# A change to a kernel

A Trainium2 kernel in raw Bass. Each change is traced through the code before it is run; then its result is given, and at the end why.

## The inputs

The reference program's inputs, by name, type and shape:

~~~text
x: float32 [1250, 768]
src: int32 [41250]
dst: int32 [41250]
L0_gnn_W1: float32 [1024, 768]
L0_gnn_att_src1: float32 [8, 128]
L0_gnn_att_dst1: float32 [8, 128]
L0_gnn_b1: float32 [1024]
L0_gnn_W2: float32 [768, 1024]
L0_gnn_att_src2: float32 [1, 768]
L0_gnn_att_dst2: float32 [1, 768]
L0_gnn_b2: float32 [768]
L0_ffn_phi: float32 [4, 1024, 768]
L0_ffn_w1: float32 [4, 768, 384]
L0_ffn_b1: float32 [4, 384]
L0_ffn_w2: float32 [4, 384, 768]
L0_ffn_b2: float32 [4, 768]
~~~

## The kernel

This version passes the check below. Parts that the changes do not touch are left out, as marked.

~~~python
import itertools
import math
import numpy as np
import concourse.bass as bass
from concourse import mybir
F32 = mybir.dt.float32
F16 = mybir.dt.float16
I32 = mybir.dt.int32
ALU = mybir.AluOpType
ACT = mybir.ActivationFunctionType
AX_X = mybir.AxisListType.X
ds = bass.ds
P = 128
N = 1250
NT = -(-N // P)
NP = NT * P
# ... lines 17 to 20 left out
D = 768
KD = D // P
HEADS = 8
C1 = HEADS * P
KC = C1 // P
EXPERTS = 4
SLOTS = 1024
HID = 384
KH = HID // P
ST = EXPERTS * SLOTS // P
STE = SLOTS // P
HALF = N // 2
BANK = 512
# ... lines 34 to 42 left out
STRIP = 32
STRIPS = P // STRIP
NO_NODE = 4095
MASK = 1e30
NONE = 2.0 ** -25
NONE_TIMES = MASK / 17.0
# ... lines 49 to 54 stand in the diff
    ((0, 0, 0, 3),), ((0, 0, 3, 2),), ((0, 0, 5, 3),), ((0, 0, 8, 2),), ((1, 0, 0, 3),), ((1, 0, 3, 4),),
)
S_NORM = 256.0
S_WEIGHT = 1024.0
S_ACT = 32.0
S_PROB = 4096.0
S_COMB = 1.0
S_TURN = 64.0
def at_least(eng, sem, value):
    if not isinstance(value, int) or value > 0:
        eng.wait_ge(sem, value)
def split_product(eng, out, lhs, rhs, first, last):
    (lh, ll), (rh, rl) = lhs, rhs
    eng.matmul(out, lh, rh, start=first, stop=False, skip_group_check=True)
    eng.matmul(out, lh, rl, start=False, stop=False, skip_group_check=True)
    return eng.matmul(out, ll, rh, start=False, stop=last, skip_group_check=True)
# ... lines 71 to 82 left out
        self.end, self.n = nc.sbuf_usable_end, 0
# ... lines 84 to 90 left out
def build(nc, x, edges, w1t, att1, gb1, w2t, att2, gb2, phi, fw1, fb1, fw2, fb2, out):
    mem = Memory(nc)
    taken = []
    def sem(name):
        taken.append(nc.alloc_semaphore(name=name))
        return taken[-1]
# ... lines 97 to 101 left out
    const = constants(nc, mem, sem)
    scratch = {
        "a1": nc.dram_tensor("a1_rows", [HEADS * NT, P], F32).ap(),
        "inv": nc.dram_tensor("inv_rows", [HEADS * len(DST_CHUNKS), BANK], F32).ap(),
        "a2": nc.dram_tensor("a2_rows", [2, NP], F32).ap(),
        "row_max": nc.dram_tensor("row_max_rows", [NT, P], F32).ap(),
        "logits": nc.dram_tensor("logits_t", [ST, P, N], F32).ap(),
        "x1": nc.dram_tensor("x1", [NP, D], F32).ap(),
# ... lines 110 to 114 left out
    mem.at = after_xw - NT * NP * 4
    ln_c = mem("ln_c", [P, NT, NP], F32)
    assert mem.at == after_xw
    mem.at = after_xw - NT * NP * 4
# ... lines 119 to 122 left out
    mem.at = after_xw + 2 * NP * 2
# ... lines 124 to 130 left out
    mem.at = temps
    in_s, in_bias = sem("in_s"), sem("in_bias")
    first_stage(nc, mem, early, sem, const, x, edges, w1t, att1, w2t, att2, gb1, h, nad1, scratch["a1"], s_row1,
                in_s, bias_col, in_bias, v2, ln_c)
    assert early.at <= after_xw
    mem.at = temps
    attend_heads(nc, mem, sem, const, ln_c, h, h1, nad1, s_row1, in_s, bias_col, in_bias, scratch["a1"],
                 scratch["inv"])
    new_part()
    mem.at = after_xw
# ... lines 141 to 144 left out
    mem.at = after_h1
    z = [mem(f"z_{q}", [P, NT, D], F16) for q in ("hi", "lo")]
    in_phi = [sem(f"in_phi{i}") for i in range(2)]
    ph_hi, ph_lo = sem("ph_hi"), sem("ph_lo")
    phf, ph, after_phi = second_layer(nc, mem, sem, const, ln_c, pt, h1t, z, v2, x2t, xw, w2t, fw1, gb2, x,
                                      scratch["a2"], scratch["x1"], phi, in_phi, ph_hi, ph_lo)
# ... lines 151 to 157 stand in the diff
    mem.at = base
# ... lines 159 to 165 stand in the diff
    mem.at = after_top
# ... lines 167 to 173 stand in the diff
    assert mem.at <= end_running
# ... lines 175 to 187 stand in the diff
    picks = mem("picks", [P, EXPERTS, EXPERTS], F32)
    one = mem("one", [P, 1], F32)
    ones = mem("ones", [P, P], F32)
    eps = mem("eps", [P, 1], F32)
    none = mem("none", [P, 1], F32)
    iota = mem("iota", [P, NP], F16)
    zeros = mem("zeros", [P, BANK], F16)
    filled, made = sem("const_filled"), sem("const_made")
    with nc.Block() as block:
        @block.gpsimd
        def _(eng):
            eng.memset(ident[:, :], 0.0).then_inc(filled, 1)
            eng.memset(picks[:, :, :], 0.0).then_inc(filled, 1)
            eng.memset(one[:, :], 1.0).then_inc(made, 1)
            eng.memset(ones[:, :], 1.0).then_inc(made, 1)
            eng.memset(eps[:, :], 1e-5).then_inc(made, 1)
            eng.memset(none[:, :], NONE).then_inc(made, 1)
            eng.memset(zeros[:, :], 0.0).then_inc(made, 1)
            eng.iota(iota[:, :], [[1, NP]], base=0, channel_multiplier=0,
                     allow_small_or_imprecise_dtypes=True).then_inc(made, 1)
            eng.wait_ge(filled, 2)
            eng.affine_select(out=ident[:, :], in_=ident[:, :], compare_op=ALU.not_equal, fill=1.0,
                              base=0, pattern=[[-1, P]], channel_multiplier=1).then_inc(made, 1)
            eng.affine_select(out=picks[:, :, :], in_=picks[:, :, :], compare_op=ALU.not_equal,
                              fill=1.0, base=0, pattern=[[1, EXPERTS], [-1, EXPERTS]],
                              channel_multiplier=0).then_inc(made, 1)
            eng.wait_ge(made, 8)
    return {"ident": ident, "picks": picks, "one": one, "ones": ones, "eps": eps, "none": none, "iota": iota, "zeros": zeros}
def first_stage(nc, mem, early, sem, const, rows, edges, w1t, att1, w2t, att2, bias, h, nad, a_rows, s_row, in_s,
                bias_col, in_bias, v2, ln_c):
    XS, XT, RING, PIECE = 4, 3, 3, 6
# ... lines 219 to 221 left out
    MOST = NT * -(-ET // GROUP)
    assert len(ON_DVE) == PIECES and PIECES % RING == 0
    early_at = early.at
    xs = early("xs", [P, XS, D], F32)
# ... lines 226 to 235 left out
    wt = [mem(f"wt_{q}", [P, KD, C1], F16) for q in ("hi", "lo")]
    after_wt = mem.at
    mem.at = wt_at
# ... lines 239 to 242 left out
    mem.at = after_wt - PIECE * HALF_PADDED * 2 // 32 * 32
# ... lines 244 to 246 left out
    mem.at = after_rows
    number = mem("number", [P, 3, N], F32)
    after_one = mem.at
    mem.at = after_wt
# ... lines 251 to 253 left out
    mem.at = after_one
# ... lines 255 to 258 left out
    dev, inv, rstd = (mem(n, [P, NT], F32) for n in ("dev", "inv", "rstd"))
# ... lines 260 to 273 left out
    mem.at = at_tiles
    minus_dst = mem("minus_dst", [P, ETP], F32)
    assert mem.at <= after_tiles
    mem.at = after_tiles
    tiles = mem("tiles", [P, NT], F16)
    ends = mem("ends", [P, 2 * NT], F32)
    top = mem("top", [2 * NT, 1], F32)
# ... lines 281 to 292 left out
    wt_hi, wt_lo = sem("fs_wt_hi"), sem("fs_wt_lo")
# ... lines 294 to 297 left out
    in_edges, iotas, pads, casts, prep = (
        sem("fs_in_edges"), sem("fs_iotas"), sem("fs_pads"), sem("fs_casts"), sem("fs_prep"))
# ... lines 300 to 376 left out
        def _(eng):
            eng.memset(level[:, :], LEVEL[0]).then_inc(levels, 1)
            eng.memset(minus_level[:, :], -LEVEL[1]).then_inc(levels, 1)
            eng.iota(up[:, :], [[1, ET]], base=1, channel_multiplier=0,
                     allow_small_or_imprecise_dtypes=True).then_inc(iotas, 1)
            eng.iota(down[:, :], [[-1, ET]], base=ET, channel_multiplier=0,
                     allow_small_or_imprecise_dtypes=True).then_inc(iotas, 1)
            eng.iota(tiles[:, :], [[1, NT]], base=0, channel_multiplier=0,
                     allow_small_or_imprecise_dtypes=True).then_inc(iotas, 1)
            eng.wait_ge(iotas, 3)
            eng.wait_ge(levels, 2)
            eng.wait_ge(casts, 7)
            for tile in range(3):
                eng.memset(number[:, tile, :], 0.0).then_inc(cleared, 1)
            eng.wait_ge(cleared, 3)
            eng.memset(number[:, 0, 0:1], 0.0).then_inc(number_ready, 2)
# ... lines 393 to 531 left out
            def finish(j):
                eng.wait_ge(ln_ready, j + 1)
                eng.scalar_tensor_tensor(ln_c[:, j, 0:N], lns[:, j % 2, :], NONE_TIMES, lns[:, j % 2, :],
                                         ALU.mult, ALU.min).then_inc(out_ready, 1)
# ... lines 536 to 689 left out
            def product(t):
                eng.wait_ge(x_lo, t + 1)
                if t >= 2:
                    eng.wait_ge(weighted_ready, t - 1)
                    eng.wait_ge(h_read, t - 1)
                for k in range(KD):
                    if t == 0:
                        eng.wait_ge(wt_lo, k + 1)
                    for c in range(2):
                        cols = slice(c * BANK, (c + 1) * BANK)
                        mm = split_product(eng, h_out(t)[:, cols], [q[:, t % XT, k, :] for q in xt],
                                           [q[:, k, cols] for q in wt], k == 0, k == KD - 1)
                mm.then_inc(h_done, 1)
# ... lines 703 to 755 left out
    STEPS = HEADS * NT
    RING = 3
# ... lines 758 to 760 left out
    top, neg_top, den, scaled, factor = (
        mem(n, [P, STEPS], F32) for n in ("top", "neg_top", "den", "scaled", "factor"))
    inv = mem("inv", [P, 2, BANK], F32)
# ... lines 764 to 767 left out
    pads, bias_ready = sem("at_pads"), sem("at_bias")
    relu_ready, base_ready, q_ready = sem("at_relu"), sem("at_base"), sem("at_q")
    neg_ready, p_ready, p_turned = sem("at_neg"), sem("at_p"), sem("at_pt")
# ... lines 771 to 824 left out
        def _(eng):
            eng.memset(q[:, :, N:NP], 0.0).then_inc(pads, 1)
            for k in range(STEPS):
                head, j = divmod(k, NT)
                eng.wait_ge(in_s, 16 * (head + 1))
                if k >= 2:
                    eng.wait_ge(q_ready, k - 1)
                eng.tensor_tensor(base[:, k % 2, 0:N], s_row[:, head % 2, 0:N], ln_c[:, j, 0:N], ALU.add)\
                   .then_inc(base_ready, 1)
# ... lines 834 to 929 left out
                        eng.tensor_scalar(spread[:, i * P:(i + 1) * P], const["ident"][:, :],
                                          factor[:, head * NT + a + i:head * NT + a + i + 1], None, ALU.mult)\
# ... lines 932 to 969 left out
def second_layer(nc, mem, sem, const, ln_c, pt, h1t, z, v2, x2t, xw, w2t, fw1, bias, x_in, a_rows, x_out, phi,
                 in_phi, ph_hi, ph_lo):
    RING = 4
# ... lines 973 to 979 left out
    mem.at = staged_at
    ew1f = mem("ew1f", [P, 2, W], F32)
    assert mem.at <= after_staged
    mem.at = after_staged
# ... lines 984 to 988 left out
    mem.at = after_soft - 2 * NP * 4
# ... lines 990 to 992 left out
    mem.at = after_staged
# ... lines 994 to 996 left out
    mem.at = after_soft
# ... lines 998 to 1000 left out
    dcol, nad, top, neg_top, den, scaled, factor = (
        mem(n, [P, NT], F32) for n in ("dcol", "nad", "top", "neg_top", "den", "scaled", "factor"))
# ... lines 1003 to 1006 left out
    in_w2 = [sem(f"sl_in_w2_{i}") for i in range(RING)]
# ... lines 1008 to 1010 left out
    nad_ready, relu_ready, base_ready, q_ready, neg_ready, p_ready = (
        sem("sl_nad"), sem("sl_relu"), sem("sl_base"), sem("sl_q"), sem("sl_neg"), sem("sl_p"))
# ... lines 1013 to 1025 left out
    with nc.psum_tensor("sl_a", [P, 3, BANK], F32) as turned3, \
            nc.psum_tensor("sl_b", [P, 5, BANK], F32) as five, nc.Block() as block:
        turned = turned3[:, :, :].rearrange("p b n -> p (b n)")
# ... lines 1029 to 1072 left out
        def _(eng):
            eng.memset(base[0:2, 1, N:NP], 0.0).then_inc(padded, 1)
            for j in range(NT):
                eng.wait_ge(in_s, 16)
                if j >= 2:
                    eng.wait_ge(q_ready, j - 1)
                eng.tensor_tensor(base[:, j % 2, :], s_row[:, :], ln_c[:, j, :], ALU.add)\
                   .then_inc(base_ready, 1)
# ... lines 1081 to 1266 left out
        def _(eng):
# ... lines 1268 to 1308 left out
            def turn_x2(j):
# ... lines 1310 to 1312 left out
                for k in range(KD):
                    mm = eng.transpose(x2_out[:, k * P:(k + 1) * P], normed[:, k * P:(k + 1) * P],
                                       const["ident"][:, :])
                mm.then_inc(x2_turned, 1)
            def inputs(j):
# ... lines 1318 to 1320 left out
                for k in range(KD):
                    if j == 0:
                        eng.wait_ge(ew1_lo, k + 1)
                    for c in range(W // BANK):
                        cols = slice(c * BANK, (c + 1) * BANK)
                        mm = split_product(eng, xw_out(j)[:, cols], [h[:, k, j * P:(j + 1) * P] for h in x2t],
# ... lines 1327 to 1338 left out
def dispatch(nc, mem, sem, const, x2t, xw, phi, fb1, running_max, hid, logits, slots_top, max_rows,
# ... lines 1340 to 1346 left out
    mem.at = after_phi
    neg = mem("neg", [P, 2], F32)
    den = mem("den", [P, 4], F32)
    inv = mem("inv", [P, 2], F32)
    g, g1, g2, th = (mem(n, [P, HID], F32) for n in ("g", "g1", "g2", "th"))
    kept = [sem(f"di_kept{i}") for i in range(2)]
    in_bias, zeroed, max_set, max_ready = (
        sem("di_in_bias"), sem("di_zeroed"), sem("di_max_set"), sem("di_max"))
# ... lines 1355 to 1360 stand in the diff
        sem("di_pt_hi"), sem("di_pt_lo"), sem("di_h"), sem("di_inv"), sem("di_gelu"), sem("di_th"))
    twice, hid_hi, hid_lo = sem("di_twice"), sem("di_hid_hi"), sem("di_hid_lo")
    max_turned, max_col, max_turned2, max_row, row_kept, in_top = (
# ... lines 1364 to 1366 left out
    top = mem("top", [P, 2], F32)
    with (
        nc.psum_tensor("di_l", [P, 3 * BANK], F32) as lp,
        nc.psum_tensor("di_t", [P, 3 * BANK], F32) as tp,
        nc.psum_tensor("di_h", [P, 2, BANK], F32) as hp,
        nc.Block() as block,
    ):
# ... lines 1374 to 1384 left out
        def _(eng):
            eng.dma_start(bias[:, :], fb1.to_broadcast([P, EXPERTS * HID])).then_inc(in_bias, 16)
            def step(s, u):
                w = (u + 1) % 2
                if s == -1:
                    eng.dma_start(phf[:, 1, :, :], phi[1, :, :, :]).then_inc(in_phi[1], 16)
                elif valid(s + 2):
                    eng.wait_ge(ph_lo, s + 1)
                    eng.dma_start(phf[:, u, :, :], phi[ds(s + 2, 1), :, :, :]).then_inc(in_phi[u], 16)
                if valid(s):
                    eng.wait_ge(lg_ready, s + 1)
                    eng.dma_start(logits[ds(s, 1), :, :], lg[:, u, :]).then_inc(kept[u], 16)
                if here(s):
                    at_least(eng, h_done, s)
                    for half, made in enumerate((pn_hi, pn_lo)):
                        eng.wait_ge(made, s + 1)
                        eng.dma_start_transpose(pt[half][:, :, :], pn[half][:, :]).then_inc(in_pt[half], 16)
            for s in range(-1, ST):
                step(s, s % 2)
            eng.wait_ge(l_done, ST)
# ... lines 1405 to 1411 stand in the diff
            eng.wait_ge(row_kept, 16)
            eng.dma_start(slots_top[:, :].rearrange("p (t n) -> p t n", t=NT),
                          max_rows.unsqueeze(0).to_broadcast([P, NT, P])).then_inc(in_top, 16)
            for u in range(2):
# ... lines 1416 to 1427 stand in the diff
                w = (u + 1) % 2
                if logits_end(s):
                    eng.wait_ge(turned_ready, 1)
                    eng.wait_ge(h_done, ST - 1)
                    eng.activation(pt[0][:, :, :].rearrange("p t n -> p (t n)"), tp[:, 0:NP],
                                   ACT.Copy, scale=S_PROB).then_inc(pt_hi, 1)
# ... lines 1434 to 1438 left out
                if logits_end(s):
                    eng.wait_ge(max_turned2, 1)
                    eng.activation(top_row[:, :], lp[0:NT, NP:NP + P], ACT.Copy, bias=-math.log(S_PROB))\
                       .then_inc(max_row, 1)
                if here(s - 2):
                    eng.wait_ge(gel, 4 * (s - 1))
                    at_least(eng, hid_hi, s - 2)
                    eng.activation(th[:, :], g2[:, :], ACT.Tanh, scale=0.7978845608028654)\
# ... lines 1447 to 1453 stand in the diff
                    at_least(eng, max_ready, s - 1)
                    at_least(eng, top_ready, s - 1)
                    at_least(eng, p_ready, s - 1)
                    at_least(eng, kept[u], 16 * ((s - u) // 2))
                    eng.activation(lg[:, u, :], lp[:, 0:N], ACT.Copy, scale=1.0 / (S_NORM * S_WEIGHT))\
                       .then_inc(lg_ready, 1)
                if valid(s):
# ... lines 1461 to 1464 left out
                    eng.activation(p[:, 0:N], lg[:, u, :], ACT.Exp, bias=neg[:, u:u + 1],
                                   accum_out=den[:, u:u + 1]).then_inc(p_ready, 1)
                if here(s):
                    eng.wait_ge(p_ready, s + 1)
                    at_least(eng, in_pt[0], 16 * s)
                    eng.activation(pn[0][:, 0:N], p[:, 0:N], ACT.Copy, scale=S_PROB).then_inc(pn_hi, 1)
            run(eng, step)
        @block.vector
        def _(eng):
            eng.wait_ge(in_bias, 16)
            eng.wait_ge(max_set, 1)
            def step(s, u):
# ... lines 1477 to 1492 left out
                if valid(s - 2):
                    k = s - 2
                    expert = k // STE
# ... lines 1496 to 1500 left out
                if here(s - 2):
                    eng.wait_ge(gel, 4 * k + 1)
                    eng.tensor_tensor(g1[:, :], g[:, :], g[:, :], ALU.mult).then_inc(gel, 1)
# ... lines 1504 to 1507 left out
                    eng.tensor_tensor(g2[:, :], g1[:, :], g[:, :], ALU.mult).then_inc(gel, 1)
                if here(s - 2):
                    k = s - 2
                    eng.wait_ge(th_ready, k + 1)
                    eng.scalar_tensor_tensor(g1[:, :], th[:, :], 1.0, g[:, :], ALU.add, ALU.mult)\
# ... lines 1513 to 1519 stand in the diff
                    at_least(eng, neg_ready, s - 1)
                    eng.tensor_reduce(top[:, u:u + 1], lg[:, u, :], AX_X, ALU.max).then_inc(top_ready, 1)
                    eng.wait_ge(top_ready, s + 1)
                    at_least(eng, p_ready, s - 1)
                    eng.tensor_scalar(neg[:, u:u + 1], top[:, u:u + 1], -1.0, None, ALU.mult)\
# ... lines 1525 to 1528 left out
                if valid(s):
                    eng.wait_ge(p_ready, s + 1)
                    at_least(eng, gel, 4 * (s - 1))
                    eng.reciprocal(inv[:, u:u + 1], den[:, u:u + 1]).then_inc(inv_ready, 1)
                    eng.wait_ge(inv_ready, 2 * s + 1)
                    eng.tensor_scalar(inv[:, u:u + 1], inv[:, u:u + 1], 1.0 / (S_PROB * S_ACT), None,
                                      ALU.mult).then_inc(inv_ready, 1)
# ... lines 1536 to 1545 left out
        def _(eng):
            eng.wait_ge(zeroed, 3)
            def step(s, u):
                w = (u + 1) % 2
                if valid(s):
                    eng.wait_ge(ph_lo, s + 1)
                    at_least(eng, lg_ready, s)
                    for k in range(KD):
                        for a, n in CHUNKS:
                            mm = split_product(eng, lp[:, a:a + n], [q[:, u, k, :] for q in ph],
# ... lines 1556 to 1558 left out
                if logits_end(s):
                    eng.wait_ge(p_ready, ST)
                    for t in range(NT):
                        mm = eng.transpose(tp[:, t * P:(t + 1) * P], p[:, t * P:(t + 1) * P],
                                           const["ident"][:, :])
                    mm.then_inc(turned_ready, 1)
                if logits_end(s):
                    eng.wait_ge(max_ready, ST)
                    eng.wait_ge(lg_ready, ST)
                    for t in range(NT):
                        mm = eng.transpose(lp[:, t * P:(t + 1) * P], running_max[:, t * P:(t + 1) * P],
                                           const["ident"][:, :])
                    mm.then_inc(max_turned, 1)
                if valid(s - 1):
                    expert = (s - 1) // STE
                    if logits_end(s):
                        eng.wait_ge(pt_lo, 1)
                    else:
                        for arrived in in_pt:
                            eng.wait_ge(arrived, 16 * s)
                    at_least(eng, gel, 4 * (s - 3) + 1)
                    for t in range(NT):
                        if logits_end(s) and t == NT // 2:
                            eng.wait_ge(max_col, 1)
                            eng.transpose(lp[0:NT, NP:NP + P], top_col[:, :], const["ident"][:, :])\
                               .then_inc(max_turned2, 1)
                        mm = split_product(eng, hp[:, w, 0:HID], [q[:, t, :] for q in pt],
                                           [q[:, t, ds(expert * HID, HID)] for q in xw],
                                           t == 0, t == NT - 1)
                    mm.then_inc(h_done, 1)
# ... lines 1589 to 1724 stand in the diff
                eng.tensor_tensor(g1[:, :], g[:, :], g[:, :], ALU.mult).then_inc(gel, 1)
                eng.wait_ge(gel, 4 * k + 2)
                eng.tensor_scalar(g1[:, :], g1[:, :], 0.044715, 1.0, ALU.mult, ALU.add).then_inc(gel, 1)
                eng.wait_ge(gel, 4 * k + 3)
                eng.tensor_tensor(g2[:, :], g1[:, :], g[:, :], ALU.mult).then_inc(gel, 1)
            def last_twice():
                eng.wait_ge(th_ready, ST)
# ... lines 1732 to 1808 stand in the diff
            return yp[:, u, :].rearrange("p (c n) -> p c n", c=2)[:, :, 0:G]
        def pairs(x, u):
            return x[:, u, :].rearrange("p (c n) -> p c n", c=2)
        def store(eng, t):
            rows = min(P, N - t * P)
            eng.wait_ge(y_ready, t + 1)
# ... lines 1815 to 1847 stand in the diff
        def _(eng):
            for k in range(K):
                eng.wait_ge(wt_hi, k + 1)
# ... lines 1851 to 1878 stand in the diff
                    for c in range(2):
                        split_product(eng, yp[:, u, c * BANK:c * BANK + G],
                                      [q[:, k, ds(t * P, P)] for q in comb],
                                      [q[:, k, c * G:(c + 1) * G] for q in wt], k == 0, False)
# ... lines 1883 to 1894 stand in the diff
    import concourse.bacc as bacc
    from concourse.bass_utils import run_bass_kernel_spmd
    given = {k.removeprefix("L0_"): np.asarray(v) for k, v in inputs.items()}
    x = np.zeros((NP, D), np.float32)
    x[:N] = given["x"]
# ... lines 1900 to 1922 left out
~~~

## The check

Each version is built for the chip and then run in the instruction-level simulator with its race detector on. The run must end, and the outputs must be finite and agree with the reference within bounds. A version can fail by a data race, a semaphore race, a deadlock, NaN or inf, wrong values, a read of memory that it has not written, or a refusal by the build. The simulator fills memory that was never written with NaN and refuses most reads of bytes that still belong to an earlier tile. The race detector takes semaphore waits and drains, with what follows from them, as order. Queue order serves between TensorE's matmuls and transposes, except in the row-tile case below; on another engine it does not order a compute instruction's write after an earlier compute instruction's read, whatever the distance. It also counts as data races, when nothing orders them, two engines on one PSUM bank and 32-partition quadrant, reads included; two matmuls from different row tiles of one tiling mode into one bank and quadrant; and two Pool instructions in which different Q7 cores both read or both write the same 16 partitions, the cores being counted from each operand's start partition. A wait on an engine's compute instruction covers its earlier compute instructions. Most reads of SBUF or PSUM bytes last written under another tensor's name are refused, padding included.

## Change 1, to the kernel above

~~~diff
--- before.py
+++ after.py
@@ -49,6 +49,7 @@
 TINY = 1e-16
 THIRD = 418
 EARLY_LOADS = 2
+FIRST_HALF = 640
 DST_CHUNKS = ((0, 4), (4, 3), (7, 3))
 PRODUCTS = (
     ((1, 1, 7, 3),), ((2, 1, 0, 3),), ((2, 1, 3, 4),), ((2, 1, 7, 3),),
@@ -151,7 +152,7 @@
     mem.at = temps
     running_max = mem("running_max", [P, NP], F32)
     end_running = mem.at
-    hid = [mem(f"hid_{q}", [P, ST, HID], F16) for q in ("hi", "lo")]
+    hid = [mem("hid_hi", [P, ST, HID + 2], F16), mem("hid_lo", [P, ST, HID], F16)]
     end_hid = mem.at
     slots_top = mem("slots_top", [P, NP], F32)
     after_top = mem.at
@@ -159,7 +160,7 @@
     comb = [mem(f"comb_{q}", [P, EXPERTS * KH, NP], F16) for q in ("hi", "lo")]
     end_comb = mem.at
     assert end_comb == after_xw
-    logits_in = mem("logits_in", [P, STE // 2, 2, HALF], F32)
+    logits_in = mem("logits_in", [P, STE // 2, 2, FIRST_HALF], F32)
     after_logits = mem.at
     assert after_logits <= temps
     in_logits = [sem(f"co_in{i}") for i in range(STE // 2)]
@@ -167,7 +168,7 @@
     last = dispatch(nc, mem, sem, const, x2t, xw, phi, fb1, running_max, hid, scratch["logits"], slots_top,
                     scratch["row_max"], phf, ph, after_phi, in_phi, ph_hi, ph_lo, logits_in, in_logits)
     mem.at = after_top
-    slot_sums = mem("slot_sums", [EXPERTS * STRIPS, NP], F32)
+    sums = mem("sums", [P, NT, EXPERTS], F32)
     after_sums = mem.at
     mem.at = after_logits
     wf2 = [mem(f"wf2_{k}", [P, D], F32) for k in range((end_running - mem.at) // (D * 4))]
@@ -175,13 +176,14 @@
     mem.at = after_sums
     in_w2 = sem("in_expert_w2")
     late_at = (nc.sbuf_usable_end - (EXPERTS * KH - len(wf2)) * D * 4) // 64 * 64
-    wf2, sums_dram, sums_kept, pads = combine(nc, mem, sem, slots_top, hid, comb, slot_sums, logits_in, scratch["logits"], wf2, late_at, fw2,
-                  in_w2, in_logits, last)
+    wf2, sum_read, in_comb = combine(nc, mem, sem, slots_top, hid, comb, sums, logits_in, scratch["logits"], wf2,
+                                     late_at, fw2, in_w2, in_logits, last)
     mem.at = end_running
     wt2 = [mem(f"wt2_{q}", [P, EXPERTS * KH, D], F16) for q in ("hi", "lo")]
     assert mem.at <= end_hid
     mem.at = after_sums
-    expert_outputs(nc, mem, sem, comb, slot_sums, sums_dram, sums_kept, pads, wf2, wt2, in_w2, fb2, scratch["x1"], out)
+    expert_outputs(nc, mem, sem, comb, sums, sum_read, in_comb, wf2, wt2, in_w2, fb2, scratch["x1"], out,
+                   const["ident"])
     assert mem.at <= late_at
 def constants(nc, mem, sem):
     ident = mem("ident", [P, P], F32)
@@ -1355,6 +1357,7 @@
     l_done, lg_ready = sem("di_l"), sem("di_lg")
     top_ready, neg_ready, p_ready, turned_ready = (
         sem("di_top"), sem("di_neg"), sem("di_p"), sem("di_turned"))
+    ones_set = sem("di_ones_set")
     pn_hi, pn_lo = sem("di_pn_hi"), sem("di_pn_lo")
     in_pt = [sem(f"di_in_pt_{q}") for q in ("hi", "lo")]
     pt_hi, pt_lo, h_done, inv_ready, gel, th_ready = (
@@ -1405,7 +1408,7 @@
             for u in range(2):
                 eng.wait_ge(kept[u], 16 * (EARLY_LOADS * 2 // 2))
             for i in range(EARLY_LOADS):
-                eng.dma_start(logits_in[:, i, :, :], logits[2 * i:2 * i + 2, :, 0:HALF]
+                eng.dma_start(logits_in[:, i, :, :], logits[2 * i:2 * i + 2, :, 0:FIRST_HALF]
                               .rearrange("s p n -> p s n")).then_inc(in_logits[i], 16)
             eng.wait_ge(max_row, 1)
             eng.dma_start(max_rows, top_row[:, :]).then_inc(row_kept, 16)
@@ -1416,12 +1419,14 @@
                 eng.wait_ge(kept[u], 16 * (ST // 2))
         @block.gpsimd
         def _(eng):
+            eng.memset(hid[0][:, :, HID:HID + 1], 1.0).then_inc(ones_set, 1)
             eng.memset(p[:, N:NP], 0.0).then_inc(zeroed, 1)
             for half in pn:
                 eng.memset(half[:, N:NP], 0.0).then_inc(zeroed, 1)
             eng.memset(running_max[:, :], -3e38).then_inc(max_set, 1)
             eng.wait_ge(max_set, 1)
             eng.wait_ge(zeroed, 3)
+            eng.wait_ge(ones_set, 1)
         @block.scalar
         def _(eng):
             def step(s, u):
@@ -1447,7 +1452,7 @@
                        .then_inc(th_ready, 1)
                 if here(s - 2):
                     eng.wait_ge(twice, s - 1)
-                    eng.activation(hid[0][:, ds(s - 2, 1), :], g1[:, :], ACT.Copy, scale=S_ACT / 2)\
+                    eng.activation(hid[0][:, ds(s - 2, 1), 0:HID], g1[:, :], ACT.Copy, scale=S_ACT / 2)\
                        .then_inc(hid_hi, 1)
                 if valid(s):
                     eng.wait_ge(l_done, s + 1)
@@ -1513,7 +1518,7 @@
                        .then_inc(twice, 1)
                     eng.wait_ge(hid_hi, k + 1)
                     eng.scalar_tensor_tensor(hid[1][:, ds(k, 1), :], g1[:, :], S_ACT / 2,
-                                             hid[0][:, ds(k, 1), :], ALU.mult, ALU.subtract)\
+                                             hid[0][:, ds(k, 1), 0:HID], ALU.mult, ALU.subtract)\
                        .then_inc(hid_lo, 1)
                 if valid(s):
                     eng.wait_ge(lg_ready, s + 1)
@@ -1589,136 +1594,143 @@
             run(eng, step)
     return {"g": g, "g1": g1, "g2": g2, "th": th, "gel": gel, "th_ready": th_ready, "twice": twice,
             "hid_hi": hid_hi, "hid_lo": hid_lo, "in_top": in_top}
-def combine(nc, mem, sem, top, hid, comb, slot_sums, lt, logits, wf, late_at, fw2, in_w, in_l, last):
+def combine(nc, mem, sem, top, hid, comb, sums, lt, logits, wf, late_at, fw2, in_w, in_l, last):
     STEPS = STE // 2
     GROUPS = 2 * EXPERTS
-    COLS = ((0, 320), (320, HALF - 320))
-    p = mem("p", [P, 2, 2, HALF], F32)
-    ps = [mem(f"ps_{q}", [P, 2, 2, HALF], F16) for q in ("hi", "lo")]
-    ones = mem("ones", [P, STRIP], F16)
-    sum_row = mem("sum_row", [P, 2, HALF], F32)
+    TILES = NT // 2
+    TOTAL = GROUPS * TILES
+    RING = 8
+    p = mem("p", [P, 2, 2, FIRST_HALF], F32)
+    ps = [mem(f"ps_{q}", [P, 2, 2, FIRST_HALF], F16) for q in ("hi", "lo")]
+    rows = [mem(f"rows_{q}", [P, TILES, HID], F16) for q in ("hi", "lo")]
     assert mem.at <= late_at
     mem.at = late_at
     wf = wf + [mem(f"wf2_{k}", [P, D], F32) for k in range(len(wf), EXPERTS * KH)]
-    sums_dram = nc.dram_tensor("slot_sums", [EXPERTS * STRIPS, N], F32).ap()
     g, g1, g2, th = (last[n] for n in ("g", "g1", "g2", "th"))
     gel, th_ready, twice, hid_hi, hid_lo = (last[n] for n in ("gel", "th_ready", "twice", "hid_hi", "hid_lo"))
-    sub_ready, p_ready, hi_ready, lo_ready, ones_ready = (
-        sem("co_sub"), sem("co_p"), sem("co_hi"), sem("co_lo"), sem("co_ones"))
-    used, bank_done, row_read = sem("co_used"), sem("co_bank"), sem("co_row_read")
-    c_hi, c_lo, pads = sem("co_chi"), sem("co_clo"), sem("co_pads")
-    sums_kept = [sem(f"co_sums_kept{i}") for i in range(2)]
+    sub_ready, p_ready, hi_ready, lo_ready = sem("co_sub"), sem("co_p"), sem("co_hi"), sem("co_lo")
+    used, bank_done = sem("co_used"), sem("co_bank")
+    c_hi, c_lo, sum_read = sem("co_chi"), sem("co_clo"), sem("co_sum_read")
+    in_comb = [sem(f"co_in_comb{t}") for t in range(TILES)]
     unscale = S_COMB / (S_PROB * S_ACT)
-    BLOCKS = [(ht, c) for ht in range(KH) for c in range(2)]
-    def groups(eng, steps, finish):
-        def one(G, v, more):
-            for i in range(1, STEPS):
-                steps(G, v, i)
-            if more:
-                steps(G + 1, 1 - v, 0)
-            finish(G, v)
-        steps(0, 0, 0)
-        one(0, 0, True)
-        one(1, 1, True)
-        with eng.Fori(1, GROUPS // 2 - 1) as pair:
-            one(2 * pair, 0, True)
-            one(2 * pair + 1, 1, True)
-        one(GROUPS - 2, 0, True)
-        one(GROUPS - 1, 1, False)
-    with (
-        nc.psum_tensor("co_c", [P, len(BLOCKS), BANK], F32) as cp,
-        nc.psum_tensor("co_s", [P, 2, BANK], F32) as sp,
-        nc.Block() as block,
-    ):
+    def part(G):
+        half, expert = divmod(G, EXPERTS)
+        return half * FIRST_HALF, FIRST_HALF if half == 0 else N - FIRST_HALF, expert
+    def done_with(eng, k):
+        G, i = divmod(k, STEPS)
+        if i == STEPS - 1:
+            eng.wait_ge(bank_done, TILES * (G + 1))
+        else:
+            eng.wait_ge(used, (STEPS - 1) * G + i + 1)
+    def walk(step, evict):
+        step(0, 0)
+        for G in range(GROUPS):
+            for i in range(2 if G else 1, STEPS):
+                step(G, i)
+            if G + 1 < GROUPS:
+                step(G + 1, 0)
+            for t in range(TILES - 1):
+                evict(G, t)
+            if G + 1 < GROUPS:
+                step(G + 1, 1)
+            evict(G, TILES - 1)
+    with nc.psum_tensor("co_c", [P, RING, BANK], F32) as cp, nc.Block() as block:
         @block.sync
         def _(eng):
-            def load(G, v, i):
-                at_least(eng, sub_ready, STEPS * (G - 1) + i + 1)
-                half, expert = G // EXPERTS, G % EXPERTS
-                eng.dma_start(lt[:, i, :, :],
-                              logits[ds(expert * STE + 2 * i, 2), :, ds(half * HALF, HALF)]
-                              .rearrange("s p n -> p s n")).then_inc(in_l[i], 16)
+            def load(G, i):
+                a, w, expert = part(G)
+                if G >= 1:
+                    eng.wait_ge(sub_ready, STEPS * (G - 1) + i + 1)
+                slots = expert * STE + 2 * i
+                eng.dma_start(lt[:, i, :, 0:w], logits[slots:slots + 2, :, a:a + w].rearrange("s p n -> p s n"))\
+                   .then_inc(in_l[i], 16)
+            def turn(G):
+                a, w, expert = part(G)
+                for t in range(TILES):
+                    m = TILES * G + t
+                    for q, made in enumerate((c_hi, c_lo)):
+                        eng.wait_ge(made, m + 1)
+                        eng.dma_start_transpose(comb[q][:, expert * KH:(expert + 1) * KH, a + t * P:a + (t + 1) * P],
+                                                rows[q][:, t, :]).then_inc(in_comb[t], 16)
             for G in range(GROUPS):
                 for i in range(EARLY_LOADS if G == 0 else 1, STEPS):
-                    load(G, G % 2, i)
+                    load(G, i)
                 if G + 1 < GROUPS:
-                    load(G + 1, (G + 1) % 2, 0)
+                    load(G + 1, 0)
                 if G == 2:
                     eng.wait_ge(hid_lo, ST)
                 if 1 <= G < GROUPS - 1:
                     for k in range(2 * G - 2, 2 * G):
                         eng.dma_start(wf[k][:, :], fw2[:, k, :]).then_inc(in_w, 16)
-        @block.gpsimd
-        def _(eng):
-            for q in comb:
-                eng.memset(q[:, :, N:NP], 0.0).then_inc(pads, 1)
-            eng.memset(slot_sums[:, :], 1.0).then_inc(pads, 1)
-            eng.memset(ones[:, :], 1.0).then_inc(ones_ready, 1)
-            eng.wait_ge(pads, 3)
+                if G >= 1:
+                    turn(G - 1)
+            turn(GROUPS - 1)
         @block.scalar
         def _(eng):
-            def step(G, v, i):
+            def step(G, i):
                 k = STEPS * G + i
                 u = i % 2
+                w = part(G)[1]
                 eng.wait_ge(sub_ready, k + 1)
-                eng.activation(p[:, u, :, :], p[:, u, :, :], ACT.Exp).then_inc(p_ready, 1)
+                eng.activation(p[:, u, :, 0:w], p[:, u, :, 0:w], ACT.Exp).then_inc(p_ready, 1)
                 eng.wait_ge(p_ready, k + 1)
-                at_least(eng, used, k - 1)
-                eng.activation(ps[0][:, u, :, :], p[:, u, :, :], ACT.Copy).then_inc(hi_ready, 1)
-                if isinstance(G, int) and G == 0 and i == 2:
+                if k >= 2:
+                    done_with(eng, k - 2)
+                eng.activation(ps[0][:, u, :, 0:w], p[:, u, :, 0:w], ACT.Copy).then_inc(hi_ready, 1)
+                if G == 0 and i == 2:
                     eng.wait_ge(gel, 4 * ST)
                     eng.activation(th[:, :], g2[:, :], ACT.Tanh, scale=0.7978845608028654).then_inc(th_ready, 1)
-                if isinstance(G, int) and G == 0 and i == 3:
+                if G == 0 and i == 3:
                     eng.wait_ge(twice, ST)
-                    eng.activation(hid[0][:, ST - 1, :], g1[:, :], ACT.Copy, scale=S_ACT / 2).then_inc(hid_hi, 1)
-            def finish(G, v):
-                half, expert = G // EXPERTS, G % EXPERTS
-                for n, (ht, c) in enumerate(BLOCKS):
-                    a, w = COLS[c]
-                    eng.wait_ge(bank_done, len(BLOCKS) * G + n + 1)
-                    eng.activation(comb[0][:, ds(expert * KH + ht, 1), ds(half * HALF + a, w)],
-                                   cp[:, n, 0:w], ACT.Copy, scale=unscale).then_inc(c_hi, 1)
-                eng.wait_ge(used, STEPS * (G + 1))
-                at_least(eng, sums_kept[v], 8 * (G - v))
-                for c, (a, w) in enumerate(COLS):
-                    eng.activation(sum_row[:, v, a:a + w], sp[:, c, 0:w], ACT.Copy,
-                                   scale=S_COMB / S_PROB)\
-                       .then_inc(row_read, 1)
-                eng.wait_ge(row_read, 2 * G + 2)
-                eng.dma_start(sums_dram[ds(expert * STRIPS, STRIPS), ds(half * HALF, HALF)],
-                              sum_row[0:P:STRIP, v, :]).then_inc(sums_kept[v], 16)
-            groups(eng, step, finish)
+                    eng.activation(hid[0][:, ST - 1, 0:HID], g1[:, :], ACT.Copy, scale=S_ACT / 2).then_inc(hid_hi, 1)
+            def evict(G, t):
+                m = TILES * G + t
+                a, w, expert = part(G)
+                eng.wait_ge(bank_done, m + 1)
+                if G >= 1:
+                    eng.wait_ge(in_comb[t], 32 * G)
+                eng.activation(rows[0][:, t, :], cp[:, m % RING, 0:HID], ACT.Copy, scale=unscale).then_inc(c_hi, 1)
+                eng.activation(sums[:, a // P + t, expert:expert + 1], cp[:, m % RING, HID:HID + 1], ACT.Copy,
+                               scale=S_COMB / S_PROB).then_inc(sum_read, 1)
+            walk(step, evict)
         @block.vector
         def _(eng):
             def subtract(G, i):
                 k = STEPS * G + i
-                half = G // EXPERTS
                 u = i % 2
+                a, w, expert = part(G)
                 eng.wait_ge(in_l[i], 16 * (G + 1))
-                at_least(eng, lo_ready, k - 1)
-                eng.tensor_tensor(p[:, u, :, :], lt[:, i, :, :],
-                                  top[:, ds(half * HALF, HALF)].unsqueeze(1)
-                                  .to_broadcast([P, 2, HALF]), ALU.subtract).then_inc(sub_ready, 1)
-            def step(G, v, i):
+                if k >= 2:
+                    eng.wait_ge(lo_ready, k - 1)
+                eng.tensor_tensor(p[:, u, :, 0:w], lt[:, i, :, 0:w],
+                                  top[:, a:a + w].unsqueeze(1).to_broadcast([P, 2, w]), ALU.subtract)\
+                   .then_inc(sub_ready, 1)
+            def step(G, i):
                 k = STEPS * G + i
                 u = i % 2
+                w = part(G)[1]
                 if i < STEPS - 1 and i != 1:
                     subtract(G, i + 1)
-                elif i == STEPS - 1 and not (isinstance(G, int) and G + 1 == GROUPS):
+                elif i == STEPS - 1 and G + 1 < GROUPS:
                     subtract(G + 1, 0)
                 eng.wait_ge(hi_ready, k + 1)
-                eng.tensor_tensor(ps[1][:, u, :, :], p[:, u, :, :], ps[0][:, u, :, :], ALU.subtract)\
+                eng.tensor_tensor(ps[1][:, u, :, 0:w], p[:, u, :, 0:w], ps[0][:, u, :, 0:w], ALU.subtract)\
                    .then_inc(lo_ready, 1)
                 if i == 1:
                     subtract(G, 2)
-            def finish(G, v):
-                half, expert = G // EXPERTS, G % EXPERTS
-                for n, (ht, c) in enumerate(BLOCKS):
-                    a, w = COLS[c]
-                    eng.wait_ge(c_hi, len(BLOCKS) * G + n + 1)
-                    place = (slice(None), ds(expert * KH + ht, 1), ds(half * HALF + a, w))
-                    eng.scalar_tensor_tensor(comb[1][place], cp[:, n, 0:w], unscale, comb[0][place],
-                                             ALU.mult, ALU.subtract).then_inc(c_lo, 1)
+                if G == 0 and i == 1:
+                    last_inputs()
+                if G == 0 and i == 2:
+                    last_twice()
+                if G == 1 and i == 1:
+                    last_low()
+            def evict(G, t):
+                m = TILES * G + t
+                eng.wait_ge(c_hi, m + 1)
+                if G >= 1:
+                    eng.wait_ge(in_comb[t], 32 * G)
+                eng.scalar_tensor_tensor(rows[1][:, t, :], cp[:, m % RING, 0:HID], unscale, rows[0][:, t, :],
+                                         ALU.mult, ALU.subtract).then_inc(c_lo, 1)
             def last_inputs():
                 k = ST - 1
                 eng.wait_ge(gel, 4 * k + 1)
@@ -1732,77 +1744,59 @@
                 eng.scalar_tensor_tensor(g1[:, :], th[:, :], 1.0, g[:, :], ALU.add, ALU.mult).then_inc(twice, 1)
             def last_low():
                 eng.wait_ge(hid_hi, ST)
-                eng.scalar_tensor_tensor(hid[1][:, ST - 1, :], g1[:, :], S_ACT / 2, hid[0][:, ST - 1, :],
+                eng.scalar_tensor_tensor(hid[1][:, ST - 1, :], g1[:, :], S_ACT / 2, hid[0][:, ST - 1, 0:HID],
                                          ALU.mult, ALU.subtract).then_inc(hid_lo, 1)
             eng.wait_ge(last["in_top"], 16)
             subtract(0, 0)
-            step(0, 0, 0)
+            walk(step, evict)
+        @block.tensor
+        def _(eng):
             for G in range(GROUPS):
-                for i in range(1, STEPS):
-                    step(G, G % 2, i)
-                    if G == 0 and i == 1:
-                        last_inputs()
-                    if G == 0 and i == 2:
-                        last_twice()
-                    if G == 1 and i == 1:
-                        last_low()
-                if G + 1 < GROUPS:
-                    step(G + 1, (G + 1) % 2, 0)
-                finish(G, G % 2)
-        @block.tensor
-        def _(eng):
-            eng.wait_ge(ones_ready, 1)
-            def group(G, v):
-                expert = G % EXPERTS
+                expert = part(G)[2]
+                if G == 2:
+                    eng.wait_ge(hid_lo, ST)
                 for i in range(STEPS):
-                    k = STEPS * G + i
-                    eng.wait_ge(lo_ready, k + 1)
-                    for n, (ht, c) in enumerate(BLOCKS):
-                        a, w = COLS[c]
-                        if i == 0:
-                            at_least(eng, c_lo, len(BLOCKS) * (G - 1) + n + 1)
+                    eng.wait_ge(lo_ready, STEPS * G + i + 1)
+                    for t in range(TILES):
+                        m = TILES * G + t
+                        bank = m % RING
+                        if i == 0 and m >= RING:
+                            eng.wait_ge(c_lo, m - RING + 1)
+                            eng.wait_ge(sum_read, m - RING + 1)
                         for s in range(2):
-                            last = split_product(
-                                eng, cp[:, n, 0:w],
-                                [q[:, ds(expert * STE + 2 * i + s, 1), ht * P:(ht + 1) * P] for q in hid],
-                                [q[:, i % 2, s, a:a + w] for q in ps],
-                                i == 0 and s == 0, i == STEPS - 1 and s == 1)
+                            slot = expert * STE + 2 * i + s
+                            high, low = (q[:, i % 2, s, t * P:(t + 1) * P] for q in ps)
+                            begin, end = i == 0 and s == 0, i == STEPS - 1 and s == 1
+                            eng.matmul(cp[:, bank, 0:HID + 1], high, hid[0][:, slot, 0:HID + 1],
+                                       start=begin, stop=False, skip_group_check=True)
+                            eng.matmul(cp[:, bank, 0:HID], high, hid[1][:, slot, :],
+                                       start=False, stop=False, skip_group_check=True)
+                            mm = eng.matmul(cp[:, bank, 0:HID + 1], low, hid[0][:, slot, 0:HID + 1],
+                                            start=False, stop=end, skip_group_check=True)
                         if i == STEPS - 1:
-                            last.then_inc(bank_done, 1)
-                    if i == 0:
-                        at_least(eng, row_read, 2 * G)
-                    for c, (a, w) in enumerate(COLS):
-                        for n, (s, q) in enumerate(itertools.product(range(2), ps)):
-                            mm = eng.matmul(sp[STRIP * n:STRIP * (n + 1), c, 0:w], ones[:, :],
-                                            q[:, i % 2, s, a:a + w], start=i == 0, stop=i == STEPS - 1,
-                                            skip_group_check=True)
-                    mm.then_inc(used, 1)
-            group(0, 0)
-            group(1, 1)
-            eng.wait_ge(hid_lo, ST)
-            with eng.Fori(1, GROUPS // 2) as pair:
-                group(2 * pair, 0)
-                group(2 * pair + 1, 1)
-    return wf, sums_dram, sums_kept, pads
-def expert_outputs(nc, mem, sem, comb, slot_sums, sums_dram, sums_kept, pads, wf, wt, in_w, fb2, x1, out):
+                            mm.then_inc(bank_done, 1)
+                    if i < STEPS - 1:
+                        mm.then_inc(used, 1)
+    return wf, sum_read, in_comb
+def expert_outputs(nc, mem, sem, comb, sums, sum_read, in_comb, wf, wt, in_w, fb2, x1, out, ident):
     K = EXPERTS * KH
     G = D // 2
-    R = EXPERTS * STRIPS
+    R = EXPERTS
     bf = mem("bf", [R, D], F32)
     bt = [mem(f"bt_{q}", [R, D], F16) for q in ("hi", "lo")]
     st = [mem(f"st_{q}", [R, NP], F16) for q in ("hi", "lo")]
-    ones = mem("ones", [R, 2], F16)
     xs = mem("xs", [P, 2, D], F32)
     y = mem("y", [P, 2, D], F32)
-    inv = mem("inv", [P, 2], F32)
-    in_b, sums_in = sem("eo_in_b"), sem("eo_sums_in")
+    total = mem("total", [P, NT], F32)
+    inv = mem("inv", [P, 2, NT], F32)
+    in_b = sem("eo_in_b")
     in_x, kept = [sem(f"eo_in_x{i}") for i in range(2)], [sem(f"eo_kept{i}") for i in range(2)]
-    ones_ready, small_hi, small_lo, wt_hi, wt_lo = (
-        sem("eo_ones"), sem("eo_small_hi"), sem("eo_small_lo"), sem("eo_wt_hi"), sem("eo_wt_lo"))
+    turned, small_hi, small_lo, wt_hi, wt_lo = (
+        sem("eo_turned"), sem("eo_small_hi"), sem("eo_small_lo"), sem("eo_wt_hi"), sem("eo_wt_lo"))
     done, inv_ready, y_ready = sem("eo_done"), sem("eo_inv"), sem("eo_y")
     with (
         nc.psum_tensor("eo_y", [P, 2, 2 * BANK], F32) as yp,
-        nc.psum_tensor("eo_r", [P, 2, BANK], F32) as rp,
+        nc.psum_tensor("eo_s", [P, 3 * BANK], F32) as tp,
         nc.Block() as block,
     ):
         def banks(u):
@@ -1815,33 +1809,24 @@
             eng.dma_start(out[t * P:t * P + rows, :], y[0:rows, t % 2, :]).then_inc(kept[t % 2], 16)
         @block.sync
         def _(eng):
-            eng.dma_start(bf[:, :], fb2.unsqueeze(1).to_broadcast([EXPERTS, STRIPS, D]))\
-               .then_inc(in_b, 16)
+            eng.dma_start(bf[:, :], fb2).then_inc(in_b, 16)
             for t in range(NT):
                 u = t % 2
                 if t >= 2:
                     eng.wait_ge(y_ready, t - 1)
                 eng.dma_start(xs[:, u, :], x1[t * P:(t + 1) * P, :]).then_inc(in_x[u], 16)
-                if t == 1:
-                    eng.wait_ge(pads, 3)
-                    for q in sums_kept:
-                        eng.wait_ge(q, 16 * EXPERTS)
-                    eng.dma_start(slot_sums[:, 0:N], sums_dram).then_inc(sums_in, 16)
                 if t >= 1:
                     store(eng, t - 1)
             store(eng, NT - 1)
             for u in range(2):
                 eng.wait_ge(kept[u], 16 * (NT // 2))
-        @block.gpsimd
-        def _(eng):
-            eng.memset(ones[:, :], 1.0).then_inc(ones_ready, 1)
         @block.scalar
         def _(eng):
             eng.wait_ge(in_w, 16 * K)
             for k in range(K):
                 eng.activation(wt[0][:, k, :], wf[k][:, :], ACT.Copy, scale=S_WEIGHT).then_inc(wt_hi, 1)
-            eng.wait_ge(sums_in, 16)
-            eng.activation(st[0][:, :], slot_sums[:, :], ACT.Copy).then_inc(small_hi, 1)
+            eng.wait_ge(turned, 1)
+            eng.activation(st[0][:, :], tp[0:R, 0:NP], ACT.Copy).then_inc(small_hi, 1)
             eng.wait_ge(in_b, 16)
             eng.activation(bt[0][:, :], bf[:, :], ACT.Copy, scale=S_WEIGHT).then_inc(small_hi, 1)
         @block.vector
@@ -1851,28 +1836,37 @@
                 eng.scalar_tensor_tensor(wt[1][:, k, :], wf[k][:, :], S_WEIGHT, wt[0][:, k, :],
                                          ALU.mult, ALU.subtract).then_inc(wt_lo, 1)
             eng.wait_ge(small_hi, 2)
-            eng.tensor_tensor(st[1][:, :], slot_sums[:, :], st[0][:, :], ALU.subtract)\
-               .then_inc(small_lo, 1)
+            eng.tensor_tensor(st[1][:, :], tp[0:R, 0:NP], st[0][:, :], ALU.subtract).then_inc(small_lo, 1)
             eng.scalar_tensor_tensor(bt[1][:, :], bf[:, :], S_WEIGHT, bt[0][:, :], ALU.mult,
                                      ALU.subtract).then_inc(small_lo, 1)
+            eng.wait_ge(sum_read, 2 * EXPERTS * (NT // 2))
+            eng.tensor_reduce(total[:, :], sums[:, :, :], AX_X, ALU.add).then_inc(inv_ready, 1)
+            eng.wait_ge(inv_ready, 1)
+            eng.reciprocal(inv[:, 0, :], total[:, :]).then_inc(inv_ready, 1)
+            eng.wait_ge(inv_ready, 2)
+            eng.tensor_scalar(inv[:, 1, :], inv[:, 0, :], 1.0 / S_WEIGHT, None, ALU.mult).then_inc(inv_ready, 1)
+            eng.wait_ge(inv_ready, 3)
             for t in range(NT):
                 u = t % 2
                 eng.wait_ge(done, t + 1)
-                eng.reciprocal(inv[:, u:u + 1], rp[:, u, 0:1]).then_inc(inv_ready, 1)
-                eng.wait_ge(inv_ready, 2 * t + 1)
-                eng.tensor_scalar(inv[:, u:u + 1], inv[:, u:u + 1], 1.0 / S_WEIGHT, None, ALU.mult)\
-                   .then_inc(inv_ready, 1)
-                eng.wait_ge(inv_ready, 2 * t + 2)
                 eng.wait_ge(in_x[u], 16 * (t // 2 + 1))
                 if t >= 2:
                     eng.wait_ge(kept[u], 16 * (t // 2))
-                eng.scalar_tensor_tensor(pairs(y, u), banks(u), inv[:, u:u + 1], pairs(xs, u),
+                eng.scalar_tensor_tensor(pairs(y, u), banks(u), inv[:, 1, t:t + 1], pairs(xs, u),
                                          ALU.mult, ALU.add).then_inc(y_ready, 1)
         @block.tensor
         def _(eng):
-            eng.wait_ge(ones_ready, 1)
+            eng.wait_ge(sum_read, 2 * EXPERTS * (NT // 2))
+            for t in range(NT):
+                mm = eng.transpose(tp[0:R, t * P:(t + 1) * P], sums[:, t, :], ident[:, :])
+            mm.then_inc(turned, 1)
+            for arrived in in_comb:
+                eng.wait_ge(arrived, 32 * EXPERTS)
             def tile(t, u):
                 at_least(eng, y_ready, t - 1)
+                if isinstance(t, int) and t == 1:
+                    for arrived in in_comb:
+                        eng.wait_ge(arrived, 32 * 2 * EXPERTS)
                 for k in range(K):
                     if isinstance(t, int) and t == 0:
                         eng.wait_ge(wt_lo, k + 1)
@@ -1883,12 +1877,9 @@
                 if isinstance(t, int) and t == 0:
                     eng.wait_ge(small_lo, 2)
                 for c in range(2):
-                    split_product(eng, yp[:, u, c * BANK:c * BANK + G],
-                                  [q[:, ds(t * P, P)] for q in st],
-                                  [q[:, c * G:(c + 1) * G] for q in bt], False, True)
-                for n, q in enumerate(st):
-                    last = eng.matmul(rp[:, u, 0:2], q[:, ds(t * P, P)], ones[:, :],
-                                      start=n == 0, stop=n == 1)
+                    last = split_product(eng, yp[:, u, c * BANK:c * BANK + G],
+                                         [q[:, ds(t * P, P)] for q in st],
+                                         [q[:, c * G:(c + 1) * G] for q in bt], False, True)
                 last.then_inc(done, 1)
             rolled(eng, tile, 0, 2, NT, NT)
 def kernel(**inputs):
~~~

### Trace

1. Hunks in order.
- `FIRST_HALF = 640`: the node halves become 640 and 610 wide.
- `hid_hi` grows to `HID + 2` columns, `logits_in` to width 640, and `slot_sums` becomes `sums` [128, 10, 4].
- dispatch: new semaphore `ones_set`, a Pool memset of column 384 of `hid[0]`, early loads 640 wide, `hid[0]` sliced `0:HID`.
- combine: products swapped so that nodes lie on partitions; `cp` is a ring of 8 banks; new `rows`, `sum_read`, `in_comb[0..4]`; DMA transposes into `comb`; ScalarE and VectorE evictions; the Pool block (memsets of the `comb` pads, `slot_sums`, `ones`) is removed; loops are unrolled.
- expert_outputs: `tp` (3 banks) replaces `rp`; PE transposes `sums`; `total` and `inv` are computed once; PE waits on `in_comb`.

2. The ones column. Pool writes `hid[0][:, :, HID:HID + 1]` and waits `ones_set >= 1` at the end of its block. The offset 384 × 2 bytes is element-aligned. ScalarE writes only `0:HID`, so the two writers touch disjoint bytes. Column 385 is never read. Whether those bytes are free when dispatch starts depends on lines left out. Nothing printed fails here.

3. Counts. STEPS = 4, GROUPS = 8, TILES = 5, so m runs 0 to 39. `used` rises 3 per group, for i = 0, 1, 2. `done_with(k)` with i < 3 waits `used >= 3G + i + 1`: k = 0 gives 1, k = 4 gives 4. With i = 3 it waits `bank_done >= 5(G + 1)`, the last matmul of the group. The Trainium skill, "TensorE: Matmul & The Clock Gate", states that matmuls complete in program order, so each increment covers the earlier reads of `ps`. `sum_read` ends at 40 = 2 × 4 × 5, equal to the waits in expert_outputs. `in_comb[t]` gains 32 per group and ends at 256 = 32 × 2 × 4. The counts agree.

4. Can the walk deadlock? ScalarE order: step(0,0..3), step(1,0), evict(0,0..3), step(1,1), evict(0,4), step(1,2). PE group 1, i = 0 uses m = 5..9, banks 5, 6, 7, 0, 1. For m = 8 it waits `c_lo >= 1` and `sum_read >= 1`; for m = 9, both at 2. These come from evict(0,0) and evict(0,1), which need only `bank_done` from group 0. step(1,1) has k = 5 and waits for `done_with(3)`, `bank_done >= 5`. step(1,2) needs `used >= 4`, which PE gives after those two evictions. evict(1,t) waits `in_comb[t] >= 32`, raised by turn(0). SP issues turn(0) after load(2,0), which waits `sub_ready >= 5`, that is subtract(1,0), issued in VectorE step(0,3). In the middle, load(G+1,3) waits for subtract(G,3), and turn(G) follows and needs only evict(G,·). At G = 2 SP waits `hid_lo >= ST`, raised in VectorE step(1,1). No cycle appears.

5. Do two engines meet on one bank during eviction? For m = 0, ScalarE issues:
- `eng.wait_ge(bank_done, m + 1)`
- `eng.activation(rows[0][:, t, :], cp[:, m % RING, 0:HID], ...).then_inc(c_hi, 1)`
- `eng.activation(sums[...], cp[:, m % RING, HID:HID + 1], ...).then_inc(sum_read, 1)`

VectorE's evict for m = 0 issues:
- `eng.wait_ge(c_hi, m + 1)`
- `eng.scalar_tensor_tensor(rows[1][:, t, :], cp[:, m % RING, 0:HID], ...)`

`c_hi` reaches 1 when the first activation completes. The second activation comes after it on ScalarE, so the wait on `c_hi` does not cover it. It reads column 384 of bank 0 on all 128 partitions; VectorE reads columns 0 to 383 of bank 0 on the same partitions.

6. Does another wait order the pair? Forward: VectorE never waits on `sum_read` in combine; only PE does. Before evict(0,0) VectorE waited `hi_ready >= 5` in step(1,0), and that copy precedes evict(0,0) on ScalarE, so it covers nothing later. For G = 0 the `in_comb` wait is skipped; for G ≥ 1 it concerns turn(G−1), whose waits on `c_hi` and `c_lo` refer to the previous group. Backward: ScalarE has no wait on `c_lo` between its two activations. The two reads stay unordered, for m = 0 and for all 40 tiles. In the old code the sums lay in `sp`, a separate tensor read only by ScalarE, so this pair is new. The Trainium skill, "PSUM — Partial Sum Buffer", states that a ScalarE read and a VectorE read of one bank and quadrant collide even on disjoint columns, and the check counts such a pair as a data race. This fault follows from the semaphores alone.

7. What is read before that point? For G = 0..3, w = 640: `lt`, `p` and `ps` are written over `0:640` and PE reads `t * P:(t + 1) * P` up to 640, all written. The matmul output is 385 fp32 columns, inside one bank. The first matmul with `start=begin` covers 385 columns; the second adds onto 384 of them. Within one group each m has its own bank, so no tile clears another's bits while it is open. `hid` slot 31 belongs to expert 3, read in group 3, after PE's `hid_lo >= ST` at G = 2.

8. The second half. For G = 4..7, w = 610, yet tile t = 4 reads `ps` columns 512 to 639. Columns 610 to 639 hold finite values written under the same name in groups 0 to 3. They produce rows for nodes 1250 to 1279, which fill the `comb` pads that the removed memsets used to clear, and `store` writes only 98 rows of the last tile. `total` for those nodes is a sum of exponentials; a zero there would give inf in `inv`, which depends on the data and comes much later.

9. The DMA transposes. Source `rows[q][:, t, :]` is [128, 384] fp16; the destination is [128, 3, 128] in SBUF at offsets that are multiples of 256 bytes. All come from SP, one stream. ScalarE and VectorE rewrite `rows` only after `in_comb[t] >= 32 * G`, and the next pair on that semaphore is issued only after those rewrites, so the count cannot be filled early. Whether the builder accepts the 3-D destination is not visible; dispatch uses a [P, NT, P] destination, but a contiguous one.

10. expert_outputs. If the block boundary does not hold PE back, `in_comb >= 128` is followed by later increments, and the first 128 are exactly groups 0 to 3 by step 9. `tp` is read by ScalarE after `turned`, and by VectorE after `small_hi >= 2`, so those reads are ordered. PSUM use is 4 + 3 = 7 banks. The assertions on `temps` and `late_at` rest on addresses left out; `rows` adds 7680 bytes, `sum_row` frees 5000.

11. Weighing. A build refusal over space or over the transpose destination is possible but not shown by the printed lines. The unordered ScalarE and VectorE reads of `cp` bank 0 in evict(0,0) are certain on every schedule and come before any second-half or output effect. The run should stop with a data race, a PSUM bank conflict.

Verdict before the run: it fails with a data race (chance of passing: 4 in 100).

### Result

The version failed with a data race.

~~~text
PsumBankConflict: PSUM bank conflict (core 0): DVE READ(co_c) and the earlier Activation READ(co_c) both use PSUM bank 0, partitions 0-31, and nothing orders them: the earlier instruction is Activation instruction #1049 and engine DVE is only synchronized with Activation instructions through #1048.
Prior Instruction I-18695 : ACT Activation out=[dt.float32@sums_123_18412_set:[[40, 128], [1, 1]]] in=[dt.float32@co_c_set+384:[[4096, 128], [1, 1]], 0, 0.000244140625, 0] func=ActivationFunctionType.Copy  update:S[co_sum_read]++1
Current Instruction I-19021 : DVE TensorScalarPtr wait:S[co_chi]>=1 out=[dt.float16@rows_lo_133_18422_set:[[1920, 128], [1, 384]]] in=[dt.float32@co_c_set:[[4096, 128], [1, 384]], 0.00000762939453125, dt.float16@rows_hi_132_18421_set:[[1920, 128], [1, 384]]] op0=AluOpType.mult reverse0=False op1=AluOpType.subtract reverse1=False apply_transpose=False is_tensor_scalar_addr=False is_scalar_tensor_tensor=True is_tensor_tensor_scan=False negate_second_output=False  update:S[co_clo]++1
~~~

## Trying a fix

Steps 5 and 6 found it: Activation #1049 is I-18695, the `sums` read at `co_c_set+384`; DVE I-19021 waits only `co_chi>=1`, through #1048. VectorE needs `sum_read >= m + 1`. Likewise `total` overlays `rows_hi` tile 4 (offset 23552 from `after_sums`), so its write needs `in_comb`.

~~~diff
--- before.py
+++ after.py
@@ -1727,5 +1727,5 @@
             def evict(G, t):
                 m = TILES * G + t
-                eng.wait_ge(c_hi, m + 1)
+                eng.wait_ge(sum_read, m + 1)
                 if G >= 1:
                     eng.wait_ge(in_comb[t], 32 * G)
@@ -1841,4 +1841,6 @@
                                      ALU.subtract).then_inc(small_lo, 1)
             eng.wait_ge(sum_read, 2 * EXPERTS * (NT // 2))
+            for arrived in in_comb:
+                eng.wait_ge(arrived, 32 * 2 * EXPERTS)
             eng.tensor_reduce(total[:, :], sums[:, :, :], AX_X, ALU.add).then_inc(inv_ready, 1)
             eng.wait_ge(inv_ready, 1)
~~~

`sum_read` reaches m + 1 only after both ScalarE reads of the tile's bank, and the first of them also wrote `rows[0]`, so one wait covers all. Both engines walk the tiles in one order, so no cycle arises. The added waits ask for 256, the final count of each `in_comb`, before `total` takes bytes that a transpose may still read. What remains is a fault in left-out lines, in the Pool memset's bytes or in the transposes. Chance of passing: 80 in 100.

The patched version produced NaN or inf.

~~~text
NonfiniteError: inv_151_20353 has 3 nonfinite elements, 0.234375%
~~~

### A second try, on top of the first

The first fault is gone: the run passes both evictions and reaches `inv`, where a fault it hid shows. The message counts 3 nonfinite elements, 0.234375% of 1280, the size of `inv[:, 0, :]`. Step 8 named the place. For G = 4 to 7 tile t = 4 spans `ps` columns 512 to 639, but only 0 to 609 are rewritten, so nodes 1250 to 1279 sum leftovers of group 3. Where those likely all underflow in fp16, `total` is 0 and its reciprocal inf. A real node's largest term keeps its sum above zero. The removed `memset(slot_sums, 1.0)` gave the padding a nonzero divisor. The repair restores that for `sums` and evicts only the 98 real rows of the last tile; a clamp on `total` would leave the padding sums data-dependent.

~~~diff
--- before.py
+++ after.py
@@ -1635,5 +1635,10 @@
                 step(G + 1, 1)
             evict(G, TILES - 1)
+    sums_set = sem("co_sums_set")
     with nc.psum_tensor("co_c", [P, RING, BANK], F32) as cp, nc.Block() as block:
+        @block.gpsimd
+        def _(eng):
+            eng.memset(sums[:, :, :], 1.0).then_inc(sums_set, 1)
+            eng.wait_ge(sums_set, 1)
         @block.sync
         def _(eng):
@@ -1691,5 +1696,8 @@
                     eng.wait_ge(in_comb[t], 32 * G)
                 eng.activation(rows[0][:, t, :], cp[:, m % RING, 0:HID], ACT.Copy, scale=unscale).then_inc(c_hi, 1)
-                eng.activation(sums[:, a // P + t, expert:expert + 1], cp[:, m % RING, HID:HID + 1], ACT.Copy,
+                if m == 0:
+                    eng.wait_ge(sums_set, 1)
+                real = min(P, N - a - t * P)
+                eng.activation(sums[0:real, a // P + t, expert:expert + 1], cp[0:real, m % RING, HID:HID + 1], ACT.Copy,
                                scale=S_COMB / S_PROB).then_inc(sum_read, 1)
             walk(step, evict)
~~~

Padding rows of `sums` stay 1.0, so `total` is 4 there and its reciprocal 0.25; real rows keep their sums. `sum_read` still ends at 40, and ScalarE waits for the memset before its first write into `sums`. The memset takes bytes that the old `slot_sums` memset also covered. The leftovers in `comb` stay finite and their rows are never stored. Most of the output products have not yet run and could still hide a fault. Chance of passing: 88 in 100.

The patched version passed the check.

The run confirms that both patches together pass; nothing ran on a chip. They cure the race and the inf. The `in_comb` wait before `total` was not tested alone, and offset 23552 rests on the left-out allocator. VectorE's read no longer overlaps the sums copy. "bytes that the old `slot_sums` memset also covered" is false: that tensor had 16 partitions, `sums` has 128. "What remains is a fault in left-out lines, in the Pool memset's bytes or in the transposes" in the first try was false too: the inf came from printed lines. Setting the stale `ps` columns to zero would not do instead: the padding sums would then be 0 and their reciprocals inf.

## Why change 1 failed

The rule comes from the Trainium skill, "PSUM — Partial Sum Buffer", and the check applies it: two engines may not touch one bank and 32-partition quadrant unordered, even for reads of disjoint columns. In the kernel before the change, ScalarE read each `cp` bank once per group, in the copy that raised `c_hi`, and the sums lay in `sp`.

The second fault has its own rule: under this check, padding that enters a reciprocal needs a defined, nonzero value where a later instruction reads the result, as `inv` is read here, even where its rows are never stored. The inf lay in the padding rows, which `store` leaves out, so the second patch does not change the stored rows.

A chip would be exposed to the first fault too: the page reports status 1004 and wrong data for colliding readers. The sums read is one column, so the overlap depends on timing (not run).

The trace in hindsight. Steps 5 and 6 decided the first result.

Steps 9 to 11 left build doubts; the program was built, so the space assertions and the 3-D transpose destination were accepted. Step 2 and the address part of step 10 rested on left-out lines, as did step 9's remark on the dispatch destination. One clause of step 9 goes too far: the next pair on `in_comb[t]` is not issued only after both rewrites, since `turn` issues the `rows[0]` transpose after `c_hi` alone, possibly before VectorE rewrites `rows[1]`. The count stays safe, because ScalarE has waited for `32 * G` before it raises `c_hi`. The possible inf in `inv` of step 8 was hidden behind the race and appeared in the first try's run; the patched version ended with finite outputs.

To carry over. When a second ScalarE read of a PSUM bank is added beside one whose semaphore releases a VectorE read of that bank, check that the awaited increment sits on ScalarE's last read of the bank, or that another wait orders the two reads; disjoint columns do not separate the two engines. When a memset of padding is removed, check what the padding holds wherever it meets a reciprocal.
